# A change to a kernel

A Trainium2 kernel in raw Bass. Each change is traced through the code before it is run; then its result is given, and at the end why.

## The inputs

From the reference program:

~~~python
kernel_name = 'mk_decoder_postln_d1_seqx_r8_bb0b5a'
~~~

The reference program's inputs, by name, type and shape:

~~~text
x: float32 [16, 128, 128]
ctx_1024: float32 [16, 128, 128]
L0_attn_Wq: float32 [128, 128]
L0_attn_bq: float32 [128]
L0_attn_Wk: float32 [128, 128]
L0_attn_bk: float32 [128]
L0_attn_Wv: float32 [128, 128]
L0_attn_bv: float32 [128]
L0_attn_Wo: float32 [128, 128]
L0_attn_bo: float32 [128]
L0_attn_Weq: float32 [128, 128]
L0_attn_beq: float32 [128]
L0_attn_Wek: float32 [128, 128]
L0_attn_bek: float32 [128]
L0_attn_amp_w: float32 [16, 128]
L0_attn_amp_b: float32 [16]
L0_attn_ph_w: float32 [16, 128]
L0_attn_ph_b: float32 [16]
L0_attn_mix_w: float32 [16, 8, 8]
L0_attn_mix_b: float32 [16, 8]
L0_attn_ln_g: float32 [128]
L0_attn_ln_b: float32 [128]
L0_xattn_Wq: float32 [128, 128]
L0_xattn_bq: float32 [128]
L0_xattn_Wk: float32 [128, 128]
L0_xattn_bk: float32 [128]
L0_xattn_Wv: float32 [128, 128]
L0_xattn_bv: float32 [128]
L0_xattn_Wo: float32 [128, 128]
L0_xattn_bo: float32 [128]
L0_ffn_gate_w: float32 [16, 128]
L0_ffn_w1: float32 [16, 128, 64]
L0_ffn_w3: float32 [16, 128, 64]
L0_ffn_w2: float32 [16, 64, 128]
~~~

## The kernel

This version passes the check below. Parts that the changes do not touch are left out, as marked.

~~~python
import math
from contextlib import ExitStack
import concourse.bass as bass
from concourse import mybir
F32 = mybir.dt.float32
BF16 = mybir.dt.bfloat16
U8 = mybir.dt.uint8
ACT = mybir.ActivationFunctionType
ALU = mybir.AluOpType
AX = mybir.AxisListType
NB = 16
S = 128
D = 128
H = 16
HD = D // H
NE = 16
INTER = 64
# ... lines 18 to 23 left out
GH = 4
NG = H // GH
# ... lines 26 to 29 left out
KC = NE * INTER // 128
# ... lines 31 to 36 left out
        self.pair, self.par = pair, par
        self.n = pair * 2 + par
    def back(self, lag):
        p = self.par - lag
        return Batch(self.pair + p // 2, p % 2)
# ... lines 42 to 44 left out
class Batch2(Batch):
    def __init__(self, quad, k):
        super().__init__(quad * 2 + k // 2, k % 2)
        self.quad, self.buf = quad, k
    def back(self, lag):
        k = self.buf - lag
        return Batch2(self.quad + k // 4, k % 4)
def slot_batch(n):
    return Batch2(n // 4, n % 4)
def unit_back(b, g, lag):
    q = g - lag
    return b.back(-(q // NG)), q % NG
def build(nc, a, k, out):
    with ExitStack() as ctx:
# ... lines 59 to 62 left out
        ident = sb("ident", [128, 128])
# ... lines 64 to 67 left out
        sel_f = sb("sel_f", [128, KC, 128])
        sel = sb("sel", [128, KC, 128], BF16)
# ... lines 70 to 79 left out
        wo_t = sb("wo_t", [128, D])
        xw_t = sb("xw_t", [128, 4, D])
# ... lines 82 to 89 left out
        bv2 = sb("bv2", [128, D])
        bo2 = sb("bo2", [128, D])
        x_tok = sb("x_tok", [128, NB, D])
        c_tok = sb("c_tok", [128, NB, D])
        x_t = sb("x_t", [128, NB * S])
# ... lines 95 to 98 left out
        v2_all = sb("v2_all", [128, NB, D])
# ... lines 100 to 105 left out
        w1 = sb("w1", [128, NE * INTER])
        w3 = sb("w3", [128, NE * INTER])
        w2 = sb("w2", [128, KC, D])
        pf = sb("pf", [128, 2, 2, S])
        rest = sb("rest", [128, 2, 2, S])
# ... lines 111 to 131 left out
        res = sb("res", [128, D])
# ... lines 133 to 152 left out
        x1 = x_tok
        x2 = c_tok
        bank = [ctx.enter_context(nc.psum_tensor(f"bank{i}", [128, 512], F32)) for i in range(8)]
# ... lines 156 to 164 left out
        in_c = sem("in_c")
        in_ffn = sem("in_ffn")
        pool_const = sem("pool_const")
        pe_set = sem("pe_set")
        dve_set = sem("dve_set")
        act_set = sem("act_set")
# ... lines 171 to 209 left out
        L1, L2 = Layer(1, slice(0, 2), 1), Layer(2, slice(0, 1), 1)
        zeroed = [sem("zeroed0"), sem("zeroed1"), sem("zeroed2")]
        TAIL1, TAIL2 = 7, 5
        turn1 = sem("turn1")
        turn1_ev = sem("turn1_ev")
        x1_out = sem("x1_out")
        v2_mm = sem("v2_mm")
        v2_ready = sem("v2_ready")
# ... lines 218 to 232 left out
        ftail = sem("ftail")
        fst = sem("fst")
# ... lines 235 to 246 stand in the diff
        def _(sp):
            sp.dma_start(ident[:], k["ident"]).then_inc(in_const, 16)
            def load_x(c, done):
                sp.dma_start(x_tok[:, 4 * c:4 * c + 4, :],
# ... lines 251 to 253 left out
            for i, n in enumerate(names):
                sp.dma_start(wn[:, i, :], a[n]).then_inc(in_qk if i < 4 else in_w, 16)
                if i == 3:
                    load_x(0, in_x0)
            for c in range(1, 4):
                load_x(c, in_x)
# ... lines 260 to 271 stand in the diff
                    sp.dma_start(scr1[bass.ds(b.n, 1)].rearrange("b a c p u t -> p (b a c) u t"),
                                 parts[b.par][:].rearrange("p a c u t -> p (a c) u t")).then_inc(L.spilled[b.par], 16)
                else:
                    sp.dma_start(scr2[bass.ds(b.n, 1)].rearrange("b a c p t -> p (b a c) t"),
                                 parts[b.par][:, :, :, 0, :].rearrange("p a c t -> p (a c) t")
                                 ).then_inc(L.spilled[b.par], 16)
            def stack(L, b):
                sp.wait_ge(L.spilled[b.par], b.pair * L.spill_step + L.spill_step)
                if L is L1:
                    if not isinstance(b.n, int) or b.n >= 2:
                        sp.wait_ge(L.scores, NG * b.n - NG)
                    stacked = L.stacked[b.par]
                else:
                    if not isinstance(b.n, int) or b.n >= 4:
                        sp.wait_ge(L.shifted, NG * b.n - 3 * NG)
                    else:
                        sp.wait_ge(L1.scores, NG * NB - (NG if b.n == 0 else 0))
# ... lines 289 to 304 left out
            def pair1(p):
                for par in range(2):
                    b = Batch(p, par)
                    if b.back(-1).live:
                        spill(L1, b.back(-1))
                    if isinstance(p, int) and p == 0:
                        sp.wait_ge(zeroed[par], 1)
# ... lines 312 to 317 stand in the diff
            def quad2(q):
                for i4 in range(4):
                    b = Batch2(q, i4)
# ... lines 321 to 323 left out
            spill(L2, Batch2(0, 0))
# ... lines 325 to 328 left out
            with sp.Fori(0, NCH) as c:
                sp.wait_ge(ftail, c * FT + FT)
                sp.dma_start(out[bass.ds(c * 4, 4)].rearrange("b t d -> t b d"), fout[:]).then_inc(stored, 16)
            sp.wait_ge(stored, 16 * NCH)
        @block.gpsimd
        def _(pool):
            def rows(dst, src):
                n = src.shape[0]
                pool.dma_start(dst, src.unsqueeze(0).broadcast_to([128, n])).then_inc(in_rows, 16)
            for r, n in enumerate(("L0_attn_bq", "L0_attn_beq", "L0_attn_bk", "L0_attn_bek", "L0_xattn_bq",
                                   "L0_xattn_bk", "L0_attn_bv")):
                pool.dma_start(bias_rows[r:r + 1, :], a[n].unsqueeze(0)).then_inc(in_bias, 16)
# ... lines 341 to 354 left out
            def remainder(L, b):
                pool.wait_ge(L.high, b.n + 1)
                if not isinstance(b.n, int) or b.n >= 1:
                    pool.wait_ge(L.low, b.n)
                pool.tensor_tensor(rest[:, :, L.kinds, :], pf[:, :, L.kinds, :], parts[b.par][:, :, 0, L.kinds, :],
                                   ALU.subtract).then_inc(L.rest, 1)
            def lowest(L, b):
                pool.wait_ge(L.mid, b.n + 1)
                with nc.allow_low_precision(reason="the third of three parts"):
                    pool.tensor_tensor(parts[b.par][:, :, 2, L.kinds, :], rest[:, :, L.kinds, :],
                                       parts[b.par][:, :, 1, L.kinds, :], ALU.subtract).then_inc(L.low, 1)
# ... lines 366 to 386 left out
            def inverse_root(b, which, step):
# ... lines 388 to 398 left out
            def slot1(p, par):
# ... lines 400 to 410 left out
            def pair1(p):
                for par in range(2):
                    slot1(p, par)
# ... lines 414 to 421 left out
            pool.tensor_tensor(xb_all[:], x_tok[:], bo1[:].unsqueeze(1).broadcast_to([128, NB, D]),
                               ALU.add).then_inc(pool_set, 1)
            pool.tensor_tensor(xl_all[:], x_tok[:], ln_b[:].unsqueeze(1).broadcast_to([128, NB, D]),
                               ALU.add).then_inc(pool_set, 1)
            slot1(0, 1)
            pair1(1)
# ... lines 428 to 448 stand in the diff
                    pool.wait_ge(v2_ready, 4)
                else:
                    pool.wait_ge(L2.pv, NG * b.n - NG)
                pool.tensor_copy(vmix[b.par][:, :, 0, :],
                                 v2_all[:, bass.ds(b.n, 1), :].rearrange("p b (h f) -> p (b h) f", f=HD)
                                 ).then_inc(L2.v_ready, 1)
            def slot2(b):
                if b.back(5).live:
                    power(L2, b.back(5), 0, 4, 1, TAIL2)
                if b.back(-3).live:
                    remainder(L2, b.back(-3))
                if b.back(1).live:
# ... lines 461 to 470 stand in the diff
            slot2(slot_batch(4))
            with pool.Fori(1, 3) as q:
                for i4 in range(1, 5):
                    slot2(Batch2(q, 0).back(-i4))
            for n in range(13, NB + 5):
                slot2(slot_batch(n))
# ... lines 477 to 480 left out
        def _(pe):
            def project(L, b, decayed):
                if not isinstance(b.n, int) or b.n >= 1:
                    pe.wait_ge(L.proj_ev, b.n * 2)
                    if decayed:
                        pe.wait_ge(L.ent_ev, b.n * 2)
# ... lines 487 to 500 left out
            def score(b, g):
# ... lines 502 to 516 left out
            def subtract_max(b, g):
# ... lines 518 to 522 left out
            def turn(b, g):
# ... lines 524 to 530 left out
            def score2(b, g):
# ... lines 532 to 540 left out
            def turn_top(b):
# ... lines 542 to 550 left out
            def score_t(b, g):
# ... lines 552 to 566 left out
            def weigh(L, b, g):
# ... lines 568 to 571 left out
                else:
                    pe.wait_ge(L.exped, u + 1)
# ... lines 574 to 583 left out
            def to_tokens(L, b, steps, read):
# ... lines 585 to 587 left out
                elif L is L2:
                    pe.wait_ge(L1.tail, (NB - 1) * TAIL1 + 1)
                for g in range(NG):
                    t = pe.transpose(bank[7][:, 128 * g:128 * g + 128], pvs[:, g, :], ident[:])
                t.then_inc(L.o_tok, 1)
            def turn_out(L, b):
                pe.wait_ge(L.normed, b.n + 1)
                pe.transpose(bank[7][:, 0:128], attn_o[:], ident[:]).then_inc(L.o_t, 1)
# ... lines 596 to 646 stand in the diff
                t = pe.transpose(bank[0][:, 128 * i:128 * i + 128], wn[:, w, :], ident[:])
            t.then_inc(pe_set, 1)
            pe.wait_ge(dve_set, DV_BIAS)
            pe.transpose(bank[3][:, 128:135], bias_perm[:], ident[0:7, 0:7])
            pe.transpose(bank[3][:, 135:142], bias_rows[:], ident[0:7, 0:7]).then_inc(pe_set, 1)
            def turn_x(c):
                for j in range(4):
                    t = pe.transpose(bank[X_BANK[c]][:, 128 * j:128 * j + 128], x_tok[:, 4 * c + j, :], ident[:])
                t.then_inc(pe_set, 1)
# ... lines 656 to 658 left out
            pe.wait_ge(act_set, 1)
# ... lines 660 to 664 left out
            t.then_inc(pe_set, 1)
            for i, w in enumerate((XV, XO)):
                pe.transpose(bank[2][:, 128 * i:128 * i + 128], wn[:, w, :], ident[:])
            pe.transpose(bank[2][:, 256:304], gates_n[:], ident[0:48, 0:48]).then_inc(pe_set, 1)
            project(L1, Batch(0, 1), True)
            pe.wait_ge(dve_set, DV_MIX)
            pe.transpose(bank[3][:, 0:128], mix_bd_n[:].rearrange("p h f -> p (h f)"), ident[:]).then_inc(pe_set, 1)
            pe.wait_ge(in_x, 3 * 16)
            for c in range(1, 4):
                turn_x(c)
            pe.wait_ge(dve_set, DV_SUP)
# ... lines 676 to 687 stand in the diff
                if b >= 4:
                    pe.wait_ge(dve_set, DV_WALL + b - 3)
                pe.matmul(bank[b % 4][:, 0:VSZ], x_t[:, 128 * b:128 * b + 128], wall[:],
# ... lines 691 to 730 stand in the diff
                                  gate_t[:], start=True, stop=True)
                m.then_inc(route_mm, 1)
# ... lines 733 to 738 left out
            def route_first(n):
                if n == 12:
                    pe.wait_ge(turn1_ev, 4)
                    pe.wait_ge(L2.tail, 4 * TAIL2)
                    turn_chunk(x2, 0, 1, turn2)
                if n == 13:
                    pe.wait_ge(turn2_ev, 1)
                    pe.wait_ge(L2.tail, 8 * TAIL2)
                    turn_chunk(x2, 1, 1, turn2)
# ... lines 748 to 751 left out
                    turn_shares(0, 1)
            slot1(0, 1)
# ... lines 754 to 772 stand in the diff
            for n in range(12, NB + 3):
                slot2(slot_batch(n))
                route_first(n)
            pe.wait_ge(L2.exped, NG * NB)
            pe.wait_ge(L2.pv_ev, NB)
            pe.wait_ge(route_ev, 1)
            pe.wait_ge(in_ffn, 4 * 16)
# ... lines 780 to 835 left out
        def _(act):
# ... lines 837 to 841 left out
            def take_projection(L, b, decayed):
# ... lines 843 to 852 left out
            def high(L, b, decayed):
                act.wait_ge(L.proj_ev, b.n * 2 + 2)
                if decayed:
                    act.wait_ge(L.ent_ev, b.n * 2 + 2)
                if not isinstance(b.n, int) or b.n >= 2:
                    act.wait_ge(L.spilled[b.par], b.pair * L.spill_step)
                act.copy(parts[b.par][:, :, 0, L.kinds, :], pf[:, :, L.kinds, :]).then_inc(L.high, 1)
            def middle(L, b):
                act.wait_ge(L.rest, b.n + 1)
                act.copy(parts[b.par][:, :, 1, L.kinds, :], rest[:, :, L.kinds, :]).then_inc(L.mid, 1)
            def exponent(L, b, g):
# ... lines 864 to 867 left out
                act.activation(prob[g % 2][:].rearrange("p h t -> p (h t)"), bank[g % 2][:], ACT.Exp
                               ).then_inc(L.exped, 1)
            def exponent2(b, g):
# ... lines 871 to 874 left out
                else:
                    act.wait_ge(L1.turned, NG * NB)
                    act.wait_ge(L1.pv, NG * NB)
                act.activation(prob2[g][:].rearrange("p h t -> p (h t)"), bank[2 + g % 2][:], ACT.Exp
                               ).then_inc(L2.exped, 1)
            def take_top(b):
                act.wait_ge(L2.top_t, b.n + 1)
                if isinstance(b.n, int) and b.n == 0:
                    act.wait_ge(zeroed[2], 1)
                if not isinstance(b.n, int) or b.n >= 2:
                    act.wait_ge(L2.shifted, NG * b.n - NG)
                act.copy(top_t[0:H, b.par, :], bank[6][0:H, 256:256 + S // 2].bitcast(BF16)).then_inc(L2.top_t_ev, 1)
            def take_turned(L, b, g):
# ... lines 888 to 892 left out
            def take_pv(L, b):
                act.wait_ge(L.pv, b.n * NG + NG)
                if not isinstance(b.n, int) or b.n >= 1:
                    act.wait_ge(L.o_tok, b.n)
                elif L is L2:
                    act.wait_ge(L1.o_tok, NB)
                act.copy(pvs[:].rearrange("p g t -> p (g t)"), bank[4 + b.par][:]).then_inc(L.pv_ev, 1)
            def take_out(L, b):
                act.wait_ge(L.o_t, b.n + 1)
                if not isinstance(b.n, int) or b.n >= 1:
                    act.wait_ge(L.o_out, b.n)
# ... lines 904 to 948 stand in the diff
            def take_c(c):
                act.wait_ge(pe_set, PE_C + c + 1)
                act.copy(c_t[:, 512 * c:512 * c + 512], bank[C_BANK[c]][:]).then_inc(act_set, 1)
            take_x(0)
            act.wait_ge(dve_set, DV_COLS)
            for par in range(2):
                take_projection(L1, Batch(0, par), True)
                high(L1, Batch(0, par), True)
                take_x(1 + par)
# ... lines 958 to 967 stand in the diff
            act.activation(ph_t[:, 1], vsz[:, :, 2 * D + H:VSZ], ACT.Tanh).then_inc(gate_step, 1)
            act.wait_ge(gate_step, 2)
            act.activation(ph_t[:, 3], ph_t[:, 1], ACT.Abs, scale=math.pi / 2).then_inc(gate_step, 1)
# ... lines 971 to 994 stand in the diff
                         ).then_inc(route_ev, 1)
            def route_exponent(lo, hi, steps):
                act.wait_ge(route, steps)
                act.activation(rt[:, 1, lo:hi, :], rt[:, 0, lo:hi, :], ACT.Exp).then_inc(route_exp, 1)
            def route_first(n):
                if n in (12, 13):
                    take_chunk(n - 12, 1, turn2, turn2_ev)
                if n == 17:
                    take_shares(0, 1)
            slot1(0, 1)
# ... lines 1005 to 1018 stand in the diff
                    slot2(Batch2(q, i4))
            for n in range(12, NB + 3):
                slot2(slot_batch(n))
                route_first(n)
            def gate(c, kk):
                u = c * KC + kk
# ... lines 1025 to 1043 left out
        def _(dve):
# ... lines 1045 to 1053 left out
            def entangled(b):
# ... lines 1055 to 1125 left out
            def mixing_factors():
# ... lines 1127 to 1137 left out
            def pick(L, b, g):
# ... lines 1139 to 1145 left out
            def maximum(b, g):
# ... lines 1147 to 1158 left out
            def maximum2(b, g):
# ... lines 1160 to 1166 left out
            def divide(L, b):
# ... lines 1168 to 1177 left out
            def moments(L, b, which, src, steps, first):
# ... lines 1179 to 1186 left out
            def residual(L, b, steps):
                dve.wait_ge(L.o_out, b.n + 1)
                if not isinstance(b.n, int) or b.n >= 1:
                    dve.wait_ge(L.tail, b.n * steps)
                dve.tensor_tensor(res[:], bank[7][:, 128:256],
                                  xb_all[:, bass.ds(b.n, 1), :].rearrange("p b n -> p (b n)"),
                                  ALU.add).then_inc(L.tail, 1)
            def norm_out(L, b, which, src, dst, steps, need):
                dve.wait_ge(L.rstd, need)
                dve.tensor_scalar(dst[:, bass.ds(b.n, 1), :].rearrange("p b n -> p (b n)"), src,
                                  mv[:, which, 0:1], rstd[:, which:which + 1],
                                  ALU.subtract, ALU.mult).then_inc(L.tail, 1)
            def mean_var(b, which, step):
                dve.wait_ge(L1.tail, b.n * TAIL1 + step)
                carry(2)
                dve.bn_aggr(mv[:, which, :], stats[:, which, :]).then_inc(L1.tail, 1)
            def add_residual(b):
                dve.wait_ge(L1.o_out, b.n + 1)
                dve.tensor_tensor(res[:], bank[7][:, 128:256],
                                  xb_all[:, bass.ds(b.n, 1), :].rearrange("p b n -> p (b n)"),
                                  ALU.add).then_inc(L1.tail, 1)
            def res_stats(b):
                dve.wait_ge(L1.tail, b.n * TAIL1 + 1)
                dve.bn_stats(stats[:, 0, :], res[:]).then_inc(L1.tail, 1)
            def centre(b):
                dve.wait_ge(L1.tail, b.n * TAIL1 + 3)
                dve.scalar_tensor_tensor(res[:], res[:], mv[:, 0, 0:1], ln_g[:], ALU.subtract, ALU.mult
                                         ).then_inc(L1.tail, 1)
            def scale_add(b):
                dve.wait_ge(L1.tail, b.n * TAIL1 + 4)
                dve.wait_ge(L1.rstd, b.n * 2 + 1)
                dve.scalar_tensor_tensor(res2[:], res[:], rstd[:, 0:1],
                                         xl_all[:, bass.ds(b.n, 1), :].rearrange("p b n -> p (b n)"),
                                         ALU.mult, ALU.add).then_inc(L1.tail, 1)
            def res2_stats(b):
                dve.wait_ge(L1.tail, b.n * TAIL1 + 5)
                dve.bn_stats(stats[:, 1, :], res2[:]).then_inc(L1.tail, 1)
            def norm_x1(b):
                dve.wait_ge(L1.rstd, b.n * 2 + 2)
                dve.tensor_scalar(x1[:, bass.ds(b.n, 1), :].rearrange("p b n -> p (b n)"), res2[:],
                                  mv[:, 1, 0:1], rstd[:, 1:2], ALU.subtract, ALU.mult).then_inc(x1_out, 1)
            def sums_reciprocal(b):
                dve.wait_ge(L1.o_tok, b.n + 1)
                o = bank[7][:].rearrange("p (h r) -> p h r", r=32)
                dve.reciprocal(rden[:], o[:, :, HD:HD + 1].rearrange("p h r -> p (h r)")).then_inc(L1.norm_step, 1)
            def normalise(b):
                o = bank[7][:].rearrange("p (h r) -> p h r", r=32)
                dve.wait_ge(L1.norm_step, b.n + 1)
                if not isinstance(b.n, int) or b.n >= 1:
# ... lines 1236 to 1326 stand in the diff
                ins.then_inc(route, 1)
                dve.wait_ge(route, done[0])
            def route_stage(n, lo, hi, at):
                def by_expert(t):
                    return t.unsqueeze(2).broadcast_to([128, hi - lo, NE])
# ... lines 1332 to 1368 left out
                    rstep(dve.tensor_tensor(r[1], r[0], s3[:, lo:hi, 1, :], ALU.subtract))
                    rstep(dve.tensor_copy(s3[:, lo:hi, 2, :], r[1]))
# ... lines 1371 to 1387 stand in the diff
            ROUTE_AT = [(0, 5), (0, 6), (0, 7), (1, 0), (1, 2), (1, 4), (1, 5), (1, 6)]
            def glu_step(c, kk):
                u = c * KC + kk
# ... lines 1391 to 1397 left out
            def finish(c, part):
                at = c * FT
                if part == 0:
                    dve.wait_ge(down, c * KC + KC)
                    dve.tensor_tensor(fres[:], bank[6][:].rearrange("p (b n) -> p b n", b=4),
                                      x2[:, bass.ds(c * 4, 4), :], ALU.add).then_inc(ftail, 1)
# ... lines 1404 to 1411 left out
                    dve.tensor_scalar(fveps[:], fmv[:, :, 1], EPS, None, ALU.add).then_inc(ftail, 1)
# ... lines 1413 to 1439 left out
def kernel(**inputs):
# ... lines 1441 to 1446 left out
    sel = _np.zeros((128, KC, 128))
# ... lines 1448 to 1473 left out
~~~

## The check

Each version is built for the chip and then run in the instruction-level simulator with its race detector on. The run must end, and the outputs must be finite and agree with the reference within bounds. A version can fail by a data race, a semaphore race, a deadlock, NaN or inf, wrong values, a read of memory that it has not written, or a refusal by the build. The simulator fills memory that was never written with NaN and refuses most reads of bytes that still belong to an earlier tile. The race detector takes semaphore waits and drains, with what follows from them, as order. Queue order serves between TensorE's matmuls and transposes, except in the row-tile case below; on another engine it does not order a compute instruction's write after an earlier compute instruction's read, whatever the distance. It also counts as data races, when nothing orders them, two engines on one PSUM bank and 32-partition quadrant, reads included; two matmuls from different row tiles of one tiling mode into one bank and quadrant; and two Pool instructions in which different Q7 cores both read or both write the same 16 partitions, the cores being counted from each operand's start partition. A wait on an engine's compute instruction covers its earlier compute instructions. Most reads of SBUF or PSUM bytes last written under another tensor's name are refused, padding included.

## Change 1, to the kernel above

~~~diff
--- before.py
+++ after.py
@@ -235,12 +235,12 @@
         inner_g = sem("inner_g")
         frs = sem("frs")
         FT = 10
-        PE_QK, PE_BIAS, PE_W, PE_MIX, PE_SUP, PE_C, PE_VSZ = 1, 2, 5, 6, 10, 10, 14
-        PE_V2 = PE_VSZ + NB
+        PE_QK, PE_BIAS, PE_W, PE_MIX, PE_SUP, PE_VSZ, PE_C = 1, 2, 5, 6, 10, 10, 26
+        PE_V2 = PE_C + 4
         PE_X = (3, 7, 8, 9)
         DV_BIAS, DV_QK, DV_COLS, DV_MIX, DV_SUP, DV_WALL = 2, 6, 10, 11, 24, 28
         DV_END = DV_WALL + NB + 2
-        X_BANK, C_BANK, V_BANK = (4, 5, 7, 4), (5, 7, 4, 5), (2, 0, 1, 2)
+        X_BANK, C_BANK = (4, 5, 7, 4), (5, 7, 4, 5)
         RT_S3 = 27
         block = ctx.enter_context(nc.Block())
         @block.sync
@@ -260,12 +260,13 @@
             for c in range(4):
                 sp.dma_start(c_tok[:, 4 * c:4 * c + 4, :],
                              a["ctx_1024"][4 * c:4 * c + 4].rearrange("b t d -> t b d")).then_inc(in_c, 16)
-            sp.dma_start(sel_f[:], k["sel"].rearrange("p (c m) -> p c m", c=KC)).then_inc(in_ffn, 16)
-            sp.dma_start(w1[:].rearrange("p (e i) -> p e i", e=NE),
-                         a["L0_ffn_w1"].rearrange("e h i -> h e i")).then_inc(in_ffn, 16)
-            sp.dma_start(w3[:].rearrange("p (e i) -> p e i", e=NE),
-                         a["L0_ffn_w3"].rearrange("e h i -> h e i")).then_inc(in_ffn, 16)
-            sp.dma_start(w2[:], a["L0_ffn_w2"].rearrange("(c e) i h -> (e i) c h", e=2)).then_inc(in_ffn, 16)
+            def load_ffn():
+                sp.dma_start(sel_f[:], k["sel"].rearrange("p (c m) -> p c m", c=KC)).then_inc(in_ffn, 16)
+                sp.dma_start(w1[:].rearrange("p (e i) -> p e i", e=NE),
+                             a["L0_ffn_w1"].rearrange("e h i -> h e i")).then_inc(in_ffn, 16)
+                sp.dma_start(w3[:].rearrange("p (e i) -> p e i", e=NE),
+                             a["L0_ffn_w3"].rearrange("e h i -> h e i")).then_inc(in_ffn, 16)
+                sp.dma_start(w2[:], a["L0_ffn_w2"].rearrange("(c e) i h -> (e i) c h", e=2)).then_inc(in_ffn, 16)
             def spill(L, b):
                 sp.wait_ge(L.low, b.n + 1)
                 if L is L1:
@@ -312,6 +313,7 @@
                     stack(L1, b)
             spill(L1, Batch(0, 0))
             pair1(0)
+            load_ffn()
             with sp.Fori(1, NB // 2 - 1) as p:
                 pair1(p)
             pair1(NB // 2 - 1)
@@ -428,21 +430,10 @@
             with pool.Fori(2, 6) as p:
                 pair1(p)
             pair1(6)
-            pair1(7)
             def residual_bias(lo, hi):
                 pool.wait_ge(x1_out, hi)
                 pool.tensor_tensor(xb_all[:, lo:hi, :], x1[:, lo:hi, :],
                                    bo2[:].unsqueeze(1).broadcast_to([128, hi - lo, D]), ALU.add).then_inc(xb2, 1)
-            pool.wait_ge(L1.low, NB)
-            remainder(L2, Batch2(0, 0))
-            lowest(L2, Batch2(0, 0))
-            residual_bias(0, 8)
-            pair1(8)
-            for i4 in (1, 2):
-                remainder(L2, Batch2(0, i4))
-                lowest(L2, Batch2(0, i4))
-            residual_bias(8, 12)
-            slot1(9, 0)
             def values2(b):
                 if isinstance(b.n, int) and b.n < 2:
                     pool.wait_ge(L1.pv, NG * NB)
@@ -461,10 +452,23 @@
                     values2(b.back(1))
                 if b.back(-3).live:
                     lowest(L2, b.back(-3))
+            def first_parts2(k):
+                remainder(L2, Batch2(0, k))
+                lowest(L2, Batch2(0, k))
+            slot1(7, 0)
+            pool.wait_ge(L1.low, NB)
+            first_parts2(0)
+            slot1(7, 1)
+            residual_bias(0, 8)
+            first_parts2(1)
+            slot1(8, 0)
+            first_parts2(2)
+            slot1(8, 1)
             slot2(slot_batch(0))
-            inverse_root(Batch(NB // 2 - 1, 1), 0, 3)
+            slot1(9, 0)
             slot2(slot_batch(1))
-            inverse_root(Batch(NB // 2 - 1, 1), 1, 7)
+            residual_bias(8, 12)
+            slot1(9, 1)
             slot2(slot_batch(2))
             residual_bias(12, NB)
             slot2(slot_batch(3))
@@ -596,51 +600,54 @@
             def out_product(L, b, w):
                 pe.wait_ge(L.o_t_ev, b.n + 1)
                 pe.matmul(bank[7][:, 128:256], attn_ot[:], w, start=True, stop=True).then_inc(L.o_out, 1)
+            def unit1(bb, g):
+                if g == 2 and bb.back(-3).live:
+                    project(L1, bb.back(-3), True)
+                b = bb.back(1)
+                if b.live:
+                    score(b, g)
+                for lag, stage in ((1, subtract_max), (2, turn)):
+                    ub, ug = unit_back(b, g, lag)
+                    if ub.live:
+                        stage(ub, ug)
+                ub, ug = unit_back(b, g, 3)
+                if ub.live:
+                    weigh(L1, ub, ug)
+                if g == 3 and bb.back(2).live:
+                    to_tokens(L1, bb.back(2), TAIL1, 1)
+                if g == 1 and bb.back(3).live:
+                    turn_out(L1, bb.back(3))
+                if g == 2 and bb.back(3).live:
+                    out_product(L1, bb.back(3), wo_t[:])
             def slot1(p, par):
-                bb = Batch(p, par)
                 for g in range(NG):
-                    if g == 2 and bb.back(-3).live:
-                        project(L1, bb.back(-3), True)
-                    b = bb.back(1)
-                    if b.live:
-                        score(b, g)
-                    for lag, stage in ((1, subtract_max), (2, turn)):
-                        ub, ug = unit_back(b, g, lag)
-                        if ub.live:
-                            stage(ub, ug)
-                    ub, ug = unit_back(b, g, 3)
-                    if ub.live:
-                        weigh(L1, ub, ug)
-                    if g == 3 and bb.back(2).live:
-                        to_tokens(L1, bb.back(2), TAIL1, 1)
-                    if g == 1 and bb.back(3).live:
-                        turn_out(L1, bb.back(3))
-                    if g == 2 and bb.back(3).live:
-                        out_product(L1, bb.back(3), wo_t[:])
+                    unit1(Batch(p, par), g)
             def pair1(p):
                 for par in range(2):
                     slot1(p, par)
+            def unit2(bb, g):
+                if g == 0 and bb.back(-3).live:
+                    project(L2, bb.back(-3), False)
+                sb_, sg_ = unit_back(bb.back(1), g, -2)
+                if sb_.live:
+                    score2(sb_, sg_)
+                tb = bb.back(2)
+                if tb.live:
+                    score_t(tb, g)
+                wb, wg = unit_back(tb, g, 2)
+                if wb.live:
+                    weigh(L2, wb, wg)
+                if g == 1 and bb.back(4).live:
+                    turn_out(L2, bb.back(4))
+                if g == 2 and bb.back(4).live:
+                    out_product(L2, bb.back(4), xw_t[:, 3, :])
+                if g == 2 and bb.back(1).live:
+                    turn_top(bb.back(1))
+                if g == 3 and bb.back(3).live:
+                    to_tokens(L2, bb.back(3), TAIL2, 1)
             def slot2(bb):
                 for g in range(NG):
-                    if g == 0 and bb.back(-3).live:
-                        project(L2, bb.back(-3), False)
-                    sb_, sg_ = unit_back(bb.back(1), g, -2)
-                    if sb_.live:
-                        score2(sb_, sg_)
-                    tb = bb.back(2)
-                    if tb.live:
-                        score_t(tb, g)
-                    wb, wg = unit_back(tb, g, 2)
-                    if wb.live:
-                        weigh(L2, wb, wg)
-                    if g == 1 and bb.back(4).live:
-                        turn_out(L2, bb.back(4))
-                    if g == 2 and bb.back(4).live:
-                        out_product(L2, bb.back(4), xw_t[:, 3, :])
-                    if g == 2 and bb.back(1).live:
-                        turn_top(bb.back(1))
-                    if g == 3 and bb.back(3).live:
-                        to_tokens(L2, bb.back(3), TAIL2, 1)
+                    unit2(bb, g)
             pe.wait_ge(in_const, 16)
             pe.wait_ge(in_qk, 4 * 16)
             for i, w in enumerate((WQ, WEQ, WK, WEK)):
@@ -676,12 +683,6 @@
             pe.matmul(bank[0][:, 0:128], wn[:, WV, :], mix_bd[:], start=True, stop=True)
             pe.matmul(bank[0][:, 128:256], bv_cols[:], mix_bd[:], start=True, stop=True).then_inc(pe_set, 1)
             project(L1, Batch(1, 0), True)
-            pe.wait_ge(in_c, 4 * 16)
-            for c in range(4):
-                pe.wait_ge(act_set, c + 2)
-                for j in range(4):
-                    t = pe.transpose(bank[C_BANK[c]][:, 128 * j:128 * j + 128], c_tok[:, 4 * c + j, :], ident[:])
-                t.then_inc(pe_set, 1)
             pe.wait_ge(dve_set, DV_WALL)
             pe.wait_ge(act_set, 4)
             for b in range(NB):
@@ -691,40 +692,46 @@
                           start=True, stop=True).then_inc(pe_set, 1)
                 if b == 7:
                     project(L1, Batch(1, 1), True)
+            pe.wait_ge(in_c, 4 * 16)
+            for c in range(4):
+                pe.wait_ge(act_set, c + 2)
+                for j in range(4):
+                    t = pe.transpose(bank[C_BANK[c]][:, 128 * j:128 * j + 128], c_tok[:, 4 * c + j, :], ident[:])
+                t.then_inc(pe_set, 1)
             pe.wait_ge(dve_set, DV_END)
             pe.wait_ge(act_set, 8)
             def turn_chunk(x, c, to, done):
                 for j in range(4):
                     t = pe.transpose(bank[to][:, 128 * j:128 * j + 128], x[:, 4 * c + j, :], ident[:])
                 t.then_inc(done, 1)
-            def project_first():
-                pe.wait_ge(L1.proj_ev, 2 * NB)
-                pe.wait_ge(L1.ent_ev, 2 * NB)
-                for c in range(3):
-                    pe.wait_ge(x1_out, 4 * c + 4)
-                    if c >= 1:
-                        pe.wait_ge(turn1_ev, c)
-                    turn_chunk(x1, c, 6, turn1)
-                pe.wait_ge(turn1_ev, 3)
-                project(L2, Batch2(0, 0), False)
-            def project_second():
-                project(L2, Batch2(0, 1), False)
-                pe.wait_ge(L1.picked, NG * NB)
-                values2(0)
-                pe.wait_ge(L1.exped, NG * NB)
-                values2(1)
-                values2(2)
-                project(L2, Batch2(0, 2), False)
             def values2(c):
                 for j in range(4):
-                    m = pe.matmul(bank[V_BANK[c]][:, 128 * j:128 * j + 128],
+                    m = pe.matmul(bank[6][:, 128 * j:128 * j + 128],
                                   c_t[:, 512 * c + 128 * j:512 * c + 128 * j + 128], xw_t[:, 2, :],
                                   start=True, stop=True)
                 m.then_inc(v2_mm, 1)
-            def turn_last_x1():
-                pe.wait_ge(x1_out, NB)
-                pe.wait_ge(v2_ready, 4)
-                turn_chunk(x1, 3, 1, turn1)
+            def begin2(n, g):
+                if (n, g) == (13, 0):
+                    pe.wait_ge(L1.proj_ev, 2 * NB)
+                    pe.wait_ge(L1.ent_ev, 2 * NB)
+                    values2(0)
+                if (n, g) == (13, 2):
+                    pe.wait_ge(v2_ready, 1)
+                    pe.wait_ge(x1_out, 4)
+                    turn_chunk(x1, 0, 6, turn1)
+                if (n, g) == (14, 0):
+                    pe.wait_ge(turn1_ev, 1)
+                if n in (14, 15, 16) and g == 0:
+                    pe.wait_ge(v2_ready, n - 13)
+                    project(L2, Batch2(0, n - 14), False)
+                if n in (14, 15, 16) and g == 2:
+                    pe.wait_ge(L2.proj_ev, 2 * n - 26)
+                    values2(n - 13)
+            def turn_x1(c):
+                pe.wait_ge(x1_out, 4 * c + 4)
+                if c >= 2:
+                    pe.wait_ge(turn1_ev, c)
+                turn_chunk(x1, c, 1, turn1)
             def logits(lo, hi, to):
                 for b in range(lo, hi):
                     m = pe.matmul(bank[to][:, NE * (b - lo):NE * (b - lo) + NE], x_t[:, 128 * b:128 * b + 128],
@@ -754,19 +761,24 @@
             pair1(1)
             with pe.Fori(2, 6) as p:
                 pair1(p)
-            pair1(6)
-            pair1(7)
-            project_first()
-            pair1(8)
-            project_second()
-            slot1(9, 0)
-            pe.wait_ge(v2_ready, 1)
-            values2(3)
-            pe.wait_ge(v2_ready, 4)
+            slot1(6, 0)
+            for n in range(13, NB + 1):
+                for g in range(NG):
+                    unit1(Batch(n // 2, n % 2), g)
+                    begin2(n, g)
+            for n in range(NB + 1, NB + 3):
+                for g in range(NG):
+                    unit1(Batch(n // 2, n % 2), g)
+                    if (n, g) == (NB + 1, 0):
+                        pe.wait_ge(v2_ready, 4)
+                    if (n, g) == (NB + 1, 2):
+                        pe.wait_ge(L1.exped, NG * NB)
+                    unit2(slot_batch(n - NB - 1), g)
+                turn_x1(n - NB)
             pe.wait_ge(L1.turned_ev, NG * NB)
-            for n in range(4):
-                slot2(slot_batch(n))
-            turn_last_x1()
+            slot2(slot_batch(2))
+            slot2(slot_batch(3))
+            turn_x1(3)
             with pe.Fori(1, 3) as q:
                 for i4 in range(4):
                     slot2(Batch2(q, i4))
@@ -904,45 +916,48 @@
                 elif L is L2:
                     act.wait_ge(L1.o_out, NB)
                 act.copy(attn_ot[:], bank[7][:, 0:128]).then_inc(L.o_t_ev, 1)
+            def unit1(bb, g):
+                if g == 2 and bb.back(-3).live:
+                    take_projection(L1, bb.back(-3), True)
+                b = bb.back(1)
+                for lag, stage in ((1, exponent), (2, take_turned)):
+                    ub, ug = unit_back(b, g, lag)
+                    if ub.live:
+                        stage(L1, ub, ug)
+                if g == 3 and bb.back(-3).live:
+                    high(L1, bb.back(-3), True)
+                if g == 2 and bb.back(2).live:
+                    take_pv(L1, bb.back(2))
+                if g == 0 and bb.back(-2).live:
+                    middle(L1, bb.back(-2))
+                if g == 1 and bb.back(3).live:
+                    take_out(L1, bb.back(3))
             def slot1(p, par):
-                bb = Batch(p, par)
                 for g in range(NG):
-                    if g == 2 and bb.back(-3).live:
-                        take_projection(L1, bb.back(-3), True)
-                    b = bb.back(1)
-                    for lag, stage in ((1, exponent), (2, take_turned)):
-                        ub, ug = unit_back(b, g, lag)
-                        if ub.live:
-                            stage(L1, ub, ug)
-                    if g == 3 and bb.back(-3).live:
-                        high(L1, bb.back(-3), True)
-                    if g == 2 and bb.back(2).live:
-                        take_pv(L1, bb.back(2))
-                    if g == 0 and bb.back(-2).live:
-                        middle(L1, bb.back(-2))
-                    if g == 1 and bb.back(3).live:
-                        take_out(L1, bb.back(3))
+                    unit1(Batch(p, par), g)
             def pair1(p):
                 for par in range(2):
                     slot1(p, par)
+            def unit2(bb, g):
+                if g == 3 and bb.back(1).live:
+                    take_top(bb.back(1))
+                if bb.back(2).live:
+                    exponent2(bb.back(2), g)
+                if g == 0 and bb.back(-3).live:
+                    take_projection(L2, bb.back(-3), False)
+                if isinstance(bb.n, int) and (bb.n, g) == (15, 0):
+                    route_exponent(0, NB // 2, 2)
+                if g == 1 and bb.back(-3).live:
+                    high(L2, bb.back(-3), False)
+                if g == 1 and bb.back(4).live:
+                    take_out(L2, bb.back(4))
+                if g == 2 and bb.back(3).live:
+                    take_pv(L2, bb.back(3))
+                if g == 3 and bb.back(-3).live:
+                    middle(L2, bb.back(-3))
             def slot2(bb):
                 for g in range(NG):
-                    if g == 3 and bb.back(1).live:
-                        take_top(bb.back(1))
-                    if bb.back(2).live:
-                        exponent2(bb.back(2), g)
-                    if g == 0 and bb.back(-3).live:
-                        take_projection(L2, bb.back(-3), False)
-                    if isinstance(bb.n, int) and (bb.n, g) == (15, 0):
-                        route_exponent(0, NB // 2, 2)
-                    if g == 1 and bb.back(-3).live:
-                        high(L2, bb.back(-3), False)
-                    if g == 1 and bb.back(4).live:
-                        take_out(L2, bb.back(4))
-                    if g == 2 and bb.back(3).live:
-                        take_pv(L2, bb.back(3))
-                    if g == 3 and bb.back(-3).live:
-                        middle(L2, bb.back(-3))
+                    unit2(bb, g)
             def take_x(c):
                 act.wait_ge(pe_set, PE_X[c])
                 act.copy(x_t[:, 512 * c:512 * c + 512], bank[X_BANK[c]][:]).then_inc(act_set, 1)
@@ -958,10 +973,7 @@
                 middle(L1, Batch(0, par))
             take_x(3)
             take_projection(L1, Batch(1, 0), True)
-            take_c(0)
             high(L1, Batch(1, 0), True)
-            for c in range(1, 4):
-                take_c(c)
             slot1(0, 0)
             act.wait_ge(dve_set, DV_WALL + NB)
             act.activation(ph_t[:, 0], vsz[:, :, 2 * D:2 * D + H], ACT.Tanh, scale=0.5).then_inc(gate_step, 1)
@@ -971,24 +983,27 @@
             act.activation(ph_t[:, 2], ph_t[:, 1], ACT.Sin, scale=math.pi / 2).then_inc(gate_step, 1)
             act.wait_ge(gate_step, 4)
             act.activation(ph_t[:, 4], ph_t[:, 3], ACT.Sin, scale=-1.0, bias=half_pi[:, 0:1]).then_inc(gate_step, 1)
+            for c in range(4):
+                take_c(c)
             act.wait_ge(dve_set, DV_END)
             def take_chunk(c, frm, made, done):
                 act.wait_ge(made, c + 1)
                 act.copy(x_t[:, 512 * c:512 * c + 512], bank[frm][:]).then_inc(done, 1)
-            def first_parts2(k):
-                take_projection(L2, Batch2(0, k), False)
-                high(L2, Batch2(0, k), False)
-                middle(L2, Batch2(0, k))
-            def take_x1():
-                for c in range(3):
-                    take_chunk(c, 6, turn1, turn1_ev)
-                act.wait_ge(L1.rest, NB)
-                for p in range(2):
-                    act.wait_ge(L1.spilled[p], NB // 2 * L1.spill_step)
-                first_parts2(0)
-            def take_second():
-                first_parts2(1)
-                first_parts2(2)
+            def begin2(n, g):
+                if (n, g) == (13, 2):
+                    take_chunk(0, 6, turn1, turn1_ev)
+                if (n, g) == (14, 0):
+                    act.wait_ge(L1.rest, NB)
+                    for p in range(2):
+                        act.wait_ge(L1.spilled[p], NB // 2 * L1.spill_step)
+                if n in (14, 15, 16):
+                    b = Batch2(0, n - 14)
+                    if g == 0:
+                        take_projection(L2, b, False)
+                    if g == 1:
+                        high(L2, b, False)
+                    if g == 3:
+                        middle(L2, b)
             def take_shares(half, frm):
                 act.wait_ge(route_t, half + 1)
                 act.copy(st[0:48, 1024 * half:1024 * half + 1024], bank[frm][0:48, :].bitcast(BF16)
@@ -1005,14 +1020,18 @@
             pair1(1)
             with act.Fori(2, 6) as p:
                 pair1(p)
-            pair1(6)
-            pair1(7)
-            take_x1()
-            pair1(8)
-            take_second()
-            slot1(9, 0)
-            for n in range(4):
-                slot2(slot_batch(n))
+            slot1(6, 0)
+            for n in range(13, NB + 1):
+                for g in range(NG):
+                    unit1(Batch(n // 2, n % 2), g)
+                    begin2(n, g)
+            for n in range(NB + 1, NB + 3):
+                for g in range(NG):
+                    unit1(Batch(n // 2, n % 2), g)
+                    unit2(slot_batch(n - NB - 1), g)
+                take_chunk(n - NB, 1, turn1, turn1_ev)
+            slot2(slot_batch(2))
+            slot2(slot_batch(3))
             take_chunk(3, 1, turn1, turn1_ev)
             with act.Fori(1, 3) as q:
                 for i4 in range(4):
@@ -1236,91 +1255,85 @@
                     dve.wait_ge(L1.o_t, b.n)
                 dve.tensor_tensor(attn_o[:].rearrange("p (h f) -> p h f", f=HD), o[:, :, 0:HD],
                                   rden[:].unsqueeze(2).broadcast_to([128, H, HD]), ALU.mult).then_inc(L1.normed, 1)
-            def slot1(p, par):
+            def unit1(p, par, g):
                 bb = Batch(p, par)
                 b, b3, b4, ahead = bb.back(1), bb.back(3), bb.back(4), bb.back(-3)
+                if b.live:
+                    pick(L1, b, g)
+                if g == 0 and b4.live:
+                    mean_var(b4, 0, 2)
+                if g == 0 and b3.live:
+                    sums_reciprocal(b3)
+                if g == 2 and b4.live:
+                    res2_stats(b4)
+                if g == 3 and b3.live:
+                    add_residual(b3)
+                if b.live:
+                    maximum(b, g)
+                if isinstance(p, int) and (p, par, g) == (0, 1, 0):
+                    mixing_factors()
+                if g == 0 and b4.live:
+                    centre(b4)
+                if g == 0 and b3.live:
+                    normalise(b3)
+                if g == 1 and b4.live:
+                    scale_add(b4)
+                if g == 2 and ahead.live:
+                    entangled(ahead)
+                if g == 2 and b4.live:
+                    mean_var(b4, 1, 6)
+                if g == 3 and b3.live:
+                    res_stats(b3)
+                if g == 3 and b4.live:
+                    norm_x1(b4)
+            def slot1(p, par):
                 for g in range(NG):
-                    if b.live:
-                        pick(L1, b, g)
-                    if g == 0 and b4.live:
-                        mean_var(b4, 0, 2)
-                    if g == 0 and b3.live:
-                        sums_reciprocal(b3)
-                    if g == 2 and b4.live:
-                        res2_stats(b4)
-                    if g == 3 and b3.live:
-                        add_residual(b3)
-                    if b.live:
-                        maximum(b, g)
-                    if isinstance(p, int) and (p, par, g) == (0, 1, 0):
-                        mixing_factors()
-                    if g == 0 and b4.live:
-                        centre(b4)
-                    if g == 0 and b3.live:
-                        normalise(b3)
-                    if g == 1 and b4.live:
-                        scale_add(b4)
-                    if g == 2 and ahead.live:
-                        entangled(ahead)
-                    if g == 2 and b4.live:
-                        mean_var(b4, 1, 6)
-                    if g == 3 and b3.live:
-                        res_stats(b3)
-                    if g == 3 and b4.live:
-                        norm_x1(b4)
+                    unit1(p, par, g)
             def pair1(p):
                 for par in range(2):
                     slot1(p, par)
-            def last_x1(unit):
-                b = Batch(NB // 2 - 1, 1)
-                if unit == 4:
-                    mean_var(b, 0, 2)
-                if unit == 5:
-                    centre(b)
-                if unit == 6:
-                    scale_add(b)
-                if unit == 7:
-                    res2_stats(b)
-                if unit == 8:
-                    mean_var(b, 1, 6)
-                if unit == 10:
-                    norm_x1(b)
-            def slot2(n, bb):
+            def unit2(bb, g):
+                n = bb.n if isinstance(bb.n, int) else None
+                if g == 3 and bb.back(4).live:
+                    residual(L2, bb.back(4), TAIL2)
+                sb_, sg_ = unit_back(bb.back(1), g, -2)
+                if sb_.live:
+                    maximum2(sb_, sg_)
+                if g == 0 and bb.back(4).live:
+                    divide(L2, bb.back(4))
+                if g == 1 and bb.back(5).live:
+                    c = bb.back(5)
+                    norm_out(L2, c, 0, res[:], x2, TAIL2, c.n + 1)
+                if g == 3 and bb.back(4).live:
+                    moments(L2, bb.back(4), 0, res[:], TAIL2, 1)
+                if n in (15, 16):
+                    route_stage(NG * (n - 15) + g, 0, NB // 2, 1)
+            def slot2(bb):
                 for g in range(NG):
-                    if g == 3 and bb.back(4).live:
-                        residual(L2, bb.back(4), TAIL2)
-                    sb_, sg_ = unit_back(bb.back(1), g, -2)
-                    if sb_.live:
-                        maximum2(sb_, sg_)
-                    if n is not None and n < 4:
-                        last_x1(NG * n + g)
-                    if g == 0 and bb.back(4).live:
-                        divide(L2, bb.back(4))
-                    if g == 1 and bb.back(5).live:
-                        c = bb.back(5)
-                        norm_out(L2, c, 0, res[:], x2, TAIL2, c.n + 1)
-                    if g == 3 and bb.back(4).live:
-                        moments(L2, bb.back(4), 0, res[:], TAIL2, 1)
-                    if n in (15, 16):
-                        route_stage(NG * (n - 15) + g, 0, NB // 2, 1)
+                    unit2(bb, g)
+            def values(c):
+                dve.wait_ge(v2_mm, c + 1)
+                dve.tensor_tensor(v2_all[:, 4 * c:4 * c + 4, :],
+                                  bank[6][:].rearrange("p (b n) -> p b n", b=4),
+                                  bv2[:].unsqueeze(1).broadcast_to([128, 4, D]), ALU.add).then_inc(v2_ready, 1)
             dve.wait_ge(in_feat, 16)
             slot1(0, 1)
             dve.wait_ge(pool_set, 2)
             pair1(1)
             with dve.Fori(2, 6) as p:
                 pair1(p)
-            pair1(6)
-            pair1(7)
-            pair1(8)
-            def values(c):
-                dve.wait_ge(v2_mm, c + 1)
-                dve.tensor_tensor(v2_all[:, 4 * c:4 * c + 4, :],
-                                  bank[V_BANK[c]][:].rearrange("p (b n) -> p b n", b=4),
-                                  bv2[:].unsqueeze(1).broadcast_to([128, 4, D]), ALU.add).then_inc(v2_ready, 1)
-            for c in range(3):
-                values(c)
-            slot1(9, 0)
-            values(3)
+            slot1(6, 0)
+            for n in range(13, NB + 1):
+                for g in range(NG):
+                    unit1(n // 2, n % 2, g)
+                    if (n, g) == (13, 0):
+                        values(0)
+                    if n > 13 and g == 2:
+                        values(n - 13)
+            for n in range(NB + 1, NB + 4):
+                for g in range(NG):
+                    unit1(n // 2, n % 2, g)
+                    unit2(slot_batch(n - NB - 1), g)
             done = [0]
             def rstep(ins):
                 done[0] += 1
@@ -1371,17 +1384,16 @@
             def scan(r, src, sh, dst):
                 rstep(dve.tensor_copy(r[dst][:, :, 0:sh], r[src][:, :, 0:sh]))
                 rstep(dve.tensor_tensor(r[dst][:, :, sh:NE], r[src][:, :, sh:NE], r[src][:, :, 0:NE - sh], ALU.add))
-            for n in range(4):
-                slot2(n, slot_batch(n))
+            slot2(slot_batch(3))
             dve.wait_ge(xb2, 3)
             dve.wait_ge(in_ffn, 4 * 16)
             dve.tensor_copy(sel[:], sel_f[:]).then_inc(sel_ready, 1)
-            slot2(4, slot_batch(4))
+            slot2(slot_batch(4))
             with dve.Fori(1, 3) as q:
                 for i4 in range(1, 5):
-                    slot2(None, Batch2(q, 0).back(-i4))
+                    slot2(Batch2(q, 0).back(-i4))
             for n in range(13, NB + 3):
-                slot2(n, slot_batch(n))
+                slot2(slot_batch(n))
             divide(L2, slot_batch(NB - 1))
             norm_out(L2, slot_batch(NB - 2), 0, res[:], x2, TAIL2, NB - 1)
             assert done[0] == RT_S3, done[0]
~~~

### Trace

1. Hunks in order.
- Constants: vsz increments of `pe_set` now come before the c turns (`PE_VSZ=10`, `PE_C=26`, `PE_V2=30`). `V_BANK` goes.
- SP: the four `in_ffn` loads move after `pair1(0)`.
- Pool: first parts of L2 batches 0..2, `residual_bias` and `slot1` up to (9,1) are interleaved. The two direct `inverse_root` calls go.
- PE: `unit1`/`unit2` are split out, the c turns follow the 16 vsz matmuls, `begin2` drives `values2` and chunk 0 on bank 6, and `turn_x1(c)` writes bank 1.
- ACT: same split. `take_c` moves after the gate activations, and `take_chunk(1)` and `take_chunk(2)` end slots 17 and 18.
- DVE: `values` reads bank 6. `unit1` runs to n=19 beside `unit2`, and `last_x1` goes.

2. Set-up counts. `pe_set` is 10 before vsz, 26 after 16 matmuls, and the c turns give 27..30. `take_c(c)` waits 26+c+1, which matches, and `PE_V2` stays 30. On PE, c=3 reuses bank 5 and waits `act_set` 5, which is `take_c(0)`. c=0 waits 2, the copy of x chunk 1 out of bank 5. ACT reaches `take_c` only after `DV_WALL + NB`, which the vsz matmuls feed, and PE issues those first. No circle shows in the printed lines. DVE's own set-up waits are left out.

3. SP. Printed waits on `in_ffn` are 4*16 on DVE and PE, both late. `pair1(0)` does not need those bytes. Moving the loads delays nothing early.

4. Bank 6 in slots 13..16. At (13,0) PE waits `L1.proj_ev` and `ent_ev` 32, whose last producers are in slot 12 (g=2, batch 15), then runs `values2(0)`. DVE `values(0)` at (13,0) gives `v2_ready` 1. At (13,2) PE waits 1 and `x1_out` 4, then turns chunk 0. DVE has finished batch 8 by then. ACT copies it; PE waits `turn1_ev` 1 at (14,0) and `v2_ready` 1, then projects batch 0. At (14,2) it waits `L2.proj_ev` 28-26=2, then `values2(1)`. (15,0) waits `v2_ready` 2; (16,0) waits 3; (16,2) waits `proj_ev` 6 and makes `values2(3)`; (17,0) waits `v2_ready` 4 before `project(L2, 3)`. Each change of owner of bank 6 has its wait.

5. Does ACT's stop at (14,0) hang? It waits `L1.rest` 16 and both `spilled` totals. `middle(L1, 15)` ran on ACT at (13,0), so `rest` is 16 by then. SP's `spill(L1, 15)` needs `low` 16 and the earlier `stack(13)` needs `scores` 48, both from slot 12 and 13 work. Pool's place for `lowest(15)` is in left-out lines. Only if it came after an inverse root fed by DVE (14,2) would there be a circle, since score (13,2) needs bank 0 after exponent (13,0) on ACT (14,1). The ACT placement of `middle` two batches ahead does not suggest that. Left open, at small weight.

6. Pool order against ACT. `middle(L2, 0)` at (14,3) waits `rest` 1, which follows Pool `slot1(7,0)`. That slot's inverse roots for batch 10 need DVE `mean_var` at (14,2), reachable with ACT past (14,2). DVE `values(1)` comes after that and needs `v2_mm` 2 from PE (14,2). Slots 15 and 16 repeat this. In slot 17 Pool `slot1(8,1)` precedes `remainder(L2, 3)`, and DVE `unit2` at g=0,1 does nothing. Slot 19 on Pool serves batch 15, where DVE has `unit1(9,1,g)`. No cycle in the printed waits.

7. `xb_all`: `residual_bias(0,8)` waits `x1_out` 8, after DVE has used those rows; 12 and 16 likewise. DVE still waits `xb2` 3 before the first L2 residual in slot 4. That write is ordered.

8. Bank 1. `turn_x1(1)` ends slot 17. L1's last read of bank 1 is exponent (15,3), and `pe.wait_ge(L1.exped, NG * NB)` at (17,2) covers it. Might `score2` use bank 1? The kept `turn_chunk(x2, 0, 1, turn2)` inside the L2 phase, with no score wait beside it, indicates bank 1 is free there. `turn_x1(2)` waits `turn1_ev` 2; `turn_x1(3)` waits 3.

9. Now the readers of `x_t`. The removed `project_first` held `pe.wait_ge(turn1_ev, 3)` before any L2 projection, so batches 0..11 were covered. The new waits before projections are `turn1_ev` 1 at (14,0), and 2 only inside `turn_x1(2)`, at the end of slot 18. `unit2` at g=0 projects `bb.back(-3)`: slot 17 has bb=0, batch 3, columns 384:512, chunk 0, covered. Slot 18 has bb=1, batch 4, columns 512:640, which is chunk 1.

10. Who writes chunk 1, and is it waited for? PE at the end of slot 17 issues `turn_chunk(x1, 1, 1, turn1)`. ACT then, after its `unit2(slot_batch(0), 3)`, runs `take_chunk(1, 1, turn1, turn1_ev)`, writing `x_t[:, 512:1024]` and raising `turn1_ev` to 2. PE goes on: `unit1(18, 0)` has no live stage (score 17 is dead, lags reach only batch 16). Next is `unit2(slot_batch(1), 0)`, whose first act is `project(L2, batch 4)`. Its printed wait is `L.proj_ev, b.n * 2` = 8. ACT reaches 8 with `take_projection` of batch 3 at (17, g=0), earlier on ACT than `take_chunk(1)`. So 8 says nothing of the copy.

11. Could another wait close it? `v2_ready` 4 and `L1.exped` 64 on PE are also met before ACT's copy. `turn1_ev` 2 is awaited later, at the end of slot 18. The rest of `project` is left out. The earlier version needed no such wait there: chunks 0..2 were awaited outside, and chunk 3 (batch 12, slot 9) was covered because `proj_ev` 24 comes from ACT after `take_chunk(3)`. Chunk 2 (batch 8, slot 5) is covered likewise by `proj_ev` 16. Only batch 4, one slot after its turn, lacks such cover.

12. Timing: ACT's copy must follow PE's transposes, while PE proceeds straight to the projection. The Trainium skill's overview page says engines run in parallel and order only through semaphores. The matmul may read `x_t[:, 512:640]` before or during ACT's write, getting the old x instead of x1. The detector counts that as unordered whatever the timing.

13. Weighing. Bank hand-overs and counts agree, and the possible hang in step 5 rests on unseen lines. The certain gap on the printed lines is the `x_t` read for batch 4 against ACT's write of chunk 1. Stale x would also make wrong values, but the race is reported first. The forecast is a data race, tempered by the hidden part of `project`.

Verdict before the run: it fails with a data race (chance of passing: 27 in 100).

### Result

The version failed with a data race.

~~~text
RaceCondition: Single-core race (core 0)
WRITE(x_t) without proper synchronization with prior op READ(x_t) which is PE instruction #1351, but this WRITE is only synchronized with PE instructions through #1350.
Prior Instruction I-2500 :  PE Matmult wait:S[proj_ev2]>=8 out=[dt.float32@bank6_set:[[512, 128], [1, 128]]] in=[dt.float32@x_t_set+512:[[2048, 128], [1, 128]], dt.float32@xw_t_set:[[512, 128], [1, 128]]] start_tensor_calc=True stop_tensor_calc=True tile_size=(128, 128) tile_position=(0, 0) 
Current Instruction I-4777 : ACT TensorCopy wait:S[turn1]>=2 out=[dt.float32@x_t_set+512:[[2048, 128], [1, 512]]] in=[dt.float32@bank1_set:[[512, 128], [1, 512]]]  update:S[turn1_ev]++1
~~~

## Trying a fix

Steps 9 to 12 found it. The message's read, PE #1351, waits `proj_ev2` 8 and reads `x_t` from column 512: batch 4's projection. The write is ACT's `take_chunk(1, 1, turn1, turn1_ev)`, waiting `turn1` 2. PE needs `turn1_ev` 2 before that projection; batches 8 and 12 already have cover.

~~~diff
--- before.py
+++ after.py
@@ -774,4 +774,6 @@
                     if (n, g) == (NB + 1, 2):
                         pe.wait_ge(L1.exped, NG * NB)
+                    if (n, g) == (NB + 2, 0):
+                        pe.wait_ge(turn1_ev, 2)
                     unit2(slot_batch(n - NB - 1), g)
                 turn_x1(n - NB)
~~~

`turn1_ev` reaches 2 only after ACT's copy of chunk 1, so batch 4's projection follows it and reads x1. The copy needs PE's turn at the end of slot 17, issued before the new wait, and ACT's work up to there needs no PE work of slot 18 in the printed lines, so no circle is expected. No count changes. A race in another bank or at a left-out line, hidden by this one, remains the main risk. Chance of passing: 82 in 100.

The patched version passed the check.

The run confirms that the added wait removes the reported race and exposes no other fault to the check; the patched version was not run on a chip. The patch cures the fault: `pe.wait_ge(turn1_ev, 2)` stands ahead of the projection that needs chunk 1. It gives up only PE's freedom to run slot 18's later work, such as `score2`, before ACT's copy has ended, and keeps the whole change.

## Why change 1 failed

The deciding rule comes from the overview page of the Trainium skill: engines run in parallel and are ordered only by semaphores. A count raised before a copy on the same engine says nothing of that copy. Before the change, `pe.wait_ge(turn1_ev, 3)` in `project_first` stood before every L2 projection. A chip would be harmed too, since batch 4 could be projected from stale or half-copied data (not run).

The trace in hindsight. Steps 9 to 11 decided it, and they hold. The write-after-read direction of the message fits step 12's case of PE reading before ACT's write.

Step 5's possible hang rested on left-out Pool lines, and step 8's view of bank 1 was inferred from `turn_chunk(x2, 0, 1, turn2)`. Part of `project` was also unseen. The patched version keeps the code of steps 5 and 8, so in the simulator neither is a fault. Its pass also supports step 11's claim that batches 8 and 12 need no added wait.

To carry over. When an up-front wait for several chunks is split into per-chunk turns inside a pipelined loop, check for each chunk's first reader that some wait at or before it on its engine is for a count reached only after that chunk's copy, since a reader one slot later may wait on a count raised before the copy.
